# A change to a kernel

A Trainium2 kernel in raw Bass. Each change is traced through the code before it is run; then its result is given, and at the end why.

## The inputs

From the reference program:

~~~python
kernel_name = 'mk_hybrid_d1_jaxref_r8_c2da5f'
~~~

The reference program's inputs, by name, type and shape:

~~~text
L0_attn_a_x: float32 [16, 512, 128]
L0_attn_a_ln0_w: float32 [128]
L0_attn_a_ln0_b: float32 [128]
L0_attn_a_ln1_w: float32 [4, 128]
L0_attn_a_ln1_b: float32 [4, 128]
L0_attn_a_ln2_w: float32 [4, 128]
L0_attn_a_ln2_b: float32 [4, 128]
L0_attn_a_time_decay: float32 [4, 128]
L0_attn_a_time_first: float32 [4, 128]
L0_attn_a_tmk: float32 [4, 128]
L0_attn_a_tmv: float32 [4, 128]
L0_attn_a_tmr: float32 [4, 128]
L0_attn_a_Wk: float32 [4, 128, 128]
L0_attn_a_Wv: float32 [4, 128, 128]
L0_attn_a_Wr: float32 [4, 128, 128]
L0_attn_a_Wo: float32 [4, 128, 128]
L0_attn_a_cmk: float32 [4, 128]
L0_attn_a_cmr: float32 [4, 128]
L0_attn_a_Wck: float32 [4, 512, 128]
L0_attn_a_Wcv: float32 [4, 128, 512]
L0_attn_a_Wcr: float32 [4, 128, 128]
L0_attn_b_w_qkv: float32 [192, 128]
L0_attn_b_w_out: float32 [128, 64]
L0_attn_b_b_out: float32 [128]
L0_ffn_w_gate: float32 [352, 128]
L0_ffn_w_up: float32 [352, 128]
L0_ffn_w_down: float32 [128, 352]
~~~

## The kernel

This version passes the check below. Parts that the changes do not touch are left out, as marked.

~~~python
from contextlib import ExitStack
import concourse.bass as bass
from concourse import mybir
F32 = mybir.dt.float32
U32 = mybir.dt.uint32
I32 = mybir.dt.int32
ALU = mybir.AluOpType
ACT = mybir.ActivationFunctionType
AX = mybir.AxisListType.X
L, NB, T, C, F, I, D = 4, 16, 512, 128, 512, 352, 64
NT = T // 128
NR = L * NB
EPS = 1e-5
JUST_OVER_1 = 1.0 + 2.0 ** -22
SIXTH_UP, LEAST_UP = JUST_OVER_1 / 6.0, JUST_OVER_1 * 1e-12
# ... lines 16 to 23 stand in the diff
Q_G, Q_U, Q_D, NQ = 0, 384, 768, 1120
KC = [(0, 128), (128, 128), (256, 96)]
Q_AT = 58
FFN_AT = NR + 5
LN2_LAG = 6
# ... lines 29 to 31 left out
class Waits:
    def __init__(self, engine):
        self.engine, self.seen = engine, {}
    def wait_ge(self, semaphore, value):
        if value > self.seen.get(semaphore, 0):
            self.seen[semaphore] = value
            self.engine.wait_ge(semaphore, value)
class Steps:
    def __init__(self, semaphore):
        self.semaphore, self.n = semaphore, 0
    def next(self):
        self.n += 1
        return self.semaphore, 1
    def so_far(self):
        return self.semaphore, self.n
class Bank:
    def __init__(self, ap):
        self.ap, self.until = ap, (None, 0)
    def hand_over(self, semaphore, value):
        before, self.until = self.until, (semaphore, value)
        return before
def hybrid_program(nc, x_in, weights, vecs, rows, fp4w, qkv, wout, mask, ident, out):
    ctx = ExitStack()
    with ctx:
        def sb(name, shape, dt=F32):
            return ctx.enter_context(nc.sbuf_tensor(name, shape, dt))
        def ring(name, n, shape):
            return [sb(f"{name}{k}", shape) for k in range(n)]
        def sem(name):
            return ctx.enter_context(nc.semaphore("s_" + name))
        class Norm:
            def __init__(self, name, size, lag=0, beside=None):
                self.size, self.lag = size, lag
                self.stats, self.z = sem(name + "_stats"), sem(name + "_z")
                if beside:
                    self.nr, self.st2, self.rs2, at = beside.nr, beside.st2, beside.rs2, NT
                else:
                    self.nr, at = sem(name + "_nr"), 0
                    self.st2, self.rs2 = ring(name + "_st", size, [128, 2 * NT, 3]), ring(name + "_rs", size, [128, 3, 2 * NT])
                self.st, self.rs = [k[:, at:at + NT, :] for k in self.st2], [k[:, :, at:at + NT] for k in self.rs2]
# ... lines 72 to 78 left out
        capt, now = sb("capt", [128, L]), sb("now", [128, L])
# ... lines 80 to 89 left out
        mhalf = sb("mhalf", [128, 2 * NT])
        ps = ctx.enter_context(nc.psum_tensor("ps", [128, 8, 512], F32))
        bank = [Bank(ps[:, k, :]) for k in range(8)]
        bT, bK, bV, bO, bF0, bF1, bR, bKV = bank
        pT, pK, pV, pO, pF0, pF1, pR, pKV = [k.ap for k in bank]
        bT2, pT2 = bT, pT
        z1, z2 = ring("z1", 2, [128, T]), ring("z2", 2, [128, T])
# ... lines 97 to 106 stand in the diff
        big = sb("big", [128, 4, T])
# ... lines 108 to 114 stand in the diff
        lent_T, lent_O, lent_V, lent_X, lent_Y, lent_M = {}, {}, {}, {}, {}, {}
        az, ax, av = z2, xc, sr
        WE = big[:, 0:2, :].rearrange("p a (k c) -> p (a k) c", k=4)
        P, PT = [kf[1], big], [kf[2], kf[0]]
        bS, pS, bY, pY = [bF0, bF1, bR, bF0], [pF0, pF1, pR, pF0], [bT, bO, bT, bO], [pT, pO, pT, pO]
        xi = ring("xi", 2, [128, T])
        iz = xi
        xsc = ring("xsc", 2, [128, 2, 32])
        hsc, ham = ring("hsc", 2, [128, 2, 88]), ring("ham", 2, [128, 11, 9])
        wsc = sb("wsc", [128, 2, 70])
        sm = ring("sm", 2, [128, 3, NT])
        n_in, n_1 = Norm("in", 2), Norm("ln1", 3)
        n_2 = Norm("ln2", 3, LN2_LAG, n_1)
        n_f, n_a = Norm("ff", 2), Norm("at", 2)
        x_here = [sem(f"x_here{b}") for b in range(4)] + [sem(f"x_here{4 * b}_on") for b in range(1, 4)]
        w_here = [sem(f"w_here{l}") for l in range(L)]
# ... lines 131 to 146 stand in the diff
        sq_done = [sem("kfsq0"), sem("kfsq1")]
        cr_mm, cr_done, kv_mm, gate_done, x_done = [sem(k) for k in ("cr_mm", "cr", "kv_mm", "gate", "x")]
        q_steps, q_y, q_xq, q_turned, wg_done, wu_done, wd_done = [sem(k) for k in (
            "q_steps", "q_y", "q_xq", "q_turned", "wg", "wu", "wd")]
        aw_mm, aw_done = sem("aw_mm"), sem("aw")
        f_res, fx_am, fx_s, fx_ri, fx_y, fx_m, fx_t, fx_q, fx_xq, f_turned, fx_done = [sem(k) for k in (
            "f_res", "fx_am", "fx_s", "fx_ri", "fx_y", "fx_m", "fx_t", "fx_q", "fx_xq", "f_turned", "fx")]
        g_mm, u_mm, silu_done, hu_done, fh_am, fh_s, fh_ri = [sem(k) for k in (
            "g_mm", "u_mm", "silu", "hu", "fh_am", "fh_s", "fh_ri")]
        fh_y, fh_m, fh_t, fh_q, fh_xq = [[sem(f"{k}{half}") for half in range(2)] for k in ("fh_y", "fh_m", "fh_t", "fh_q", "fh_xq")]
        h_turned, hq_done = [[sem(f"{k}{n}") for n in range(3)] for k in ("h_turned", "hq")]
        fx_x, down_mm, f_x = sem("fx_x"), sem("down_mm"), sem("f_x")
        a_bias, a_turned, ax_done, ag_mm, av_mm, ag_done, av_done = [sem(k) for k in (
            "a_bias", "a_turned", "ax", "ag_mm", "av_mm", "ag", "av")]
        sim_mm, msk_done, amax_done, ap_done, ari_done, p_turned, pt_done, pv_mm, a_x = [sem(k) for k in (
# ... lines 162 to 164 left out
        to_toks = lambda k: row[:, k:k + 1, :].to_broadcast([128, NT, 128])
        blocks = lambda a: a.rearrange("p (k b) -> p k b", b=16)
        spread = lambda s, n: s.unsqueeze(2).to_broadcast([128, n, 16])
        w_of = lambda r, k: W[:, r // NB, k * 128:(k + 1) * 128]
        v_of = lambda r, k: vec[:, k, r // NB:r // NB + 1]
# ... lines 170 to 176 stand in the diff
            return t - FFN_AT if FFN_AT <= t < FFN_AT + NB else t - FFN2_AT + NB if FFN2_AT <= t < FFN2_AT + NB else None
        def att_job(t):
            return t - ATT_AT if ATT_AT <= t < ATT_AT + NB else None
        def vector():
            e = nc.vector
            w = Waits(e)
            def stats(g, n, src):
                w.wait_ge(g.nr, n + g.lag - g.size + 1)
                for k in range(NT // 2):
                    last = e.bn_stats(g.of(g.st, n)[:, 2 * k:2 * k + 2, :].rearrange("p a s -> p (a s)"),
                                      src[:, k * 256:(k + 1) * 256].rearrange("p (a c) -> p c a", a=2))
                last.then_inc(g.stats, 1)
            def prepare_vectors():
                w.wait_ge(small_here, 48)
                e.tensor_scalar(omt[:, :, :], vec[:, TMK:TMR + 1, :], -1.0, 1.0, ALU.mult, ALU.add).then_inc(vecs_done, 1)
                e.tensor_scalar(capt[:, :], vec[:, TF, :], -1.0, CAP, ALU.mult, ALU.add).then_inc(capt_done, 1)
                e.tensor_tensor(cw[:, :, :], vec[:, CMK:CMR + 1, :], vec[:, LN2W:LN2W + 1, :].to_broadcast([128, 2, L]), ALU.mult).then_inc(vecs_done, 1)
                e.tensor_tensor(cp[:, :, :], vec[:, CMK:CMR + 1, :], vec[:, LN2B:LN2B + 1, :].to_broadcast([128, 2, L]), ALU.mult).then_inc(vecs_done, 1)
                w.wait_ge(vecs_done, 3)
                e.tensor_tensor(cz[:, :, :], vec[:, LN2W:LN2W + 1, :].to_broadcast([128, 2, L]), cw[:, :, :], ALU.subtract).then_inc(vecs_done, 1)
                w.wait_ge(ew_done, 1)
                e.tensor_scalar(wneg[:, :], ew[:, :], -1.0, None, ALU.mult).then_inc(vecs_done, 1)
                w.wait_ge(capt_done, 1)
                e.tensor_tensor(capt[:, :], capt[:, :], ew[:, :], ALU.add).then_inc(vecs_done, 1)
                e.tensor_tensor(now[:, :], vec[:, TF, :], ew[:, :], ALU.subtract).then_inc(vecs_done, 1)
            def prepare(u):
                if u in (0, 4, 8, 12):
                    prepare_layer(u // 4)
# ... lines 205 to 211 stand in the diff
                    for k, (matrix, mix) in enumerate(((WK, TMK), (WV, TMV), (WR, TMR))):
                        e.tensor_scalar(WE[:, 2 * k, :], wk(matrix), vec[:, mix, 0:1], None, ALU.mult)
                        e.tensor_scalar(WE[:, 2 * k + 1, :], wk(matrix), omt[:, mix - TMK, 0:1], None, ALU.mult).then_inc(we_done, 1)
            def block_max(am, values):
                return e.tensor_reduce(am, values, AX, ALU.max, apply_absolute_value=True)
            def block_scale(s, am):
                return e.tensor_scalar(s, am, SIXTH_UP, LEAST_UP, ALU.mult, ALU.max)
# ... lines 219 to 227 left out
            def weights_rounded(u):
                if u == 0:
# ... lines 230 to 234 left out
                    e.tensor_scalar(qm, qm, 1.0, MAGIC, ALU.max, ALU.mult).then_inc(q_steps, 1)
                    w.wait_ge(q_steps, 5)
                    e.tensor_tensor(qt, qw, qm, ALU.add).then_inc(q_steps, 1)
                    w.wait_ge(q_steps, 6)
                    e.tensor_tensor(qt, qt, qm, ALU.subtract).then_inc(q_steps, 1)
            def init_stats(b):
                if 0 <= b < NB:
                    w.wait_ge(x_here[b if b < 4 else 3 + b // 4], 16 if b < 4 else 64)
                    stats(n_in, b, X[b])
            def init_affine(b):
                if 0 <= b < NB:
                    w.wait_ge(small_here, 48)
                    w.wait_ge(n_in.z, b + 1)
                    e.tensor_tensor(by_tok(iz[b % 2]), by_tok(iz[b % 2]), to_toks(0), ALU.mult).then_inc(in_x, 1)
                    w.wait_ge(in_x, 2 * b + 1)
                    e.tensor_tensor(by_tok(X[b]), by_tok(iz[b % 2]), to_toks(1), ALU.add).then_inc(in_x, 1)
            def bn1(r):
# ... lines 252 to 257 stand in the diff
                    w.wait_ge(dh1_done, r + 1 - EARLY)
                    e.scalar_tensor_tensor(out=xt[r % 2][:, :], in0=dh1[r % 2][:, :], scalar=v_of(r, TMK), in1=h1[r % 2][:, 0:T],
                                           op0=ALU.mult, op1=ALU.add).then_inc(xt_done, 1)
            def mix_rt(r):
                if EARLY <= r < NR:
                    w.wait_ge(r_mm, r - 2)
                    w.wait_ge(dh1_done, r + 1 - EARLY)
                    e.scalar_tensor_tensor(out=sr[r % 3][:, :], in0=dh1[r % 2][:, :], scalar=v_of(r, TMR), in1=h1[r % 2][:, 0:T],
                                           op0=ALU.mult, op1=ALU.add).then_inc(xr_done, 1)
            def mix_v(r):
                if EARLY <= r < NR:
                    w.wait_ge(v_mm, r - 1)
                    w.wait_ge(dh1_done, r + 1 - EARLY)
                    e.scalar_tensor_tensor(out=xv[r % 2][:, :], in0=dh1[r % 2][:, :], scalar=v_of(r, TMV), in1=h1[r % 2][:, 0:T],
                                           op0=ALU.mult, op1=ALU.add).then_inc(xv_done, 1)
            def scan_pp(r):
                if 0 <= r < NR:
                    w.wait_ge(vecs_done, VECS)
                    w.wait_ge(consts, PADS)
                    w.wait_ge(d_done, r - 1)
                    w.wait_ge(k_done, r + 1)
                    e.tensor_tensor_scan(pp[r % 2][:, 1:T + 1], col(wneg, r).to_broadcast([128, T]), pK[:, :], -1e38,
                                         ALU.add, ALU.max).then_inc(pp_done, 1)
            def sub_d(r):
                if 0 <= r < NR:
                    w.wait_ge(args_done, r - 1)
                    w.wait_ge(argr_done, r - 1)
# ... lines 285 to 331 stand in the diff
                    e.tensor_tensor(X[r % NB][:, :], X[r % NB][:, :], pO[:, :], ALU.add).then_inc(xa_done, 1)
            def bn2(r):
                if 0 <= r < NR:
                    w.wait_ge(xa_done, r + 1)
                    stats(n_2, r, X[r % NB])
            def mix_k(r):
                if 0 <= r < NR:
# ... lines 339 to 341 left out
                    e.scalar_tensor_tensor(out=xk[r % 2][:, :], in0=pT2[:, :], scalar=cw[:, 0, r // NB:r // NB + 1], in1=past[r % 2][:, 0, :],
                                           op0=ALU.mult, op1=ALU.add).then_inc(xm_done, 1)
            def mix_r(r):
                if 0 <= r < NR:
# ... lines 346 to 348 left out
                    e.scalar_tensor_tensor(out=xc[r % 2][:, :], in0=pT2[:, :], scalar=cw[:, 1, r // NB:r // NB + 1], in1=past[r % 2][:, 1, :],
                                           op0=ALU.mult, op1=ALU.add).then_inc(xm_done, 1)
            def gate(r):
                if 0 <= r < NR:
                    w.wait_ge(cr_done, r + 1)
                    w.wait_ge(kv_mm, r + 1)
                    e.scalar_tensor_tensor(out=cr[r % 2][:, :], in0=cr[r % 2][:, :], scalar=1.0, in1=pKV[:, :],
                                           op0=ALU.add, op1=ALU.mult).then_inc(gate_done, 1)
            def f_bn(n):
                if n in range(2 * NB):
                    w.wait_ge(f_res if n < NB else a_x, n % NB + 1)
                    stats(n_f, n, X[n % NB])
# ... lines 361 to 374 left out
            def fx_add(n):
                if n in range(2 * NB):
                    w.wait_ge(fx_m, n + 1)
                    e.scalar_tensor_tensor(out=fz[n % 3][:, 0:T], in0=pX[:, :], scalar=FLOOR, in1=fz[n % 3][:, 0:T],
                                           op0=ALU.max, op1=ALU.subtract).then_inc(fx_t, 1)
            def fx_sub(n):
                if n in range(2 * NB):
                    w.wait_ge(fx_t, n + 1)
                    e.scalar_tensor_tensor(out=fz[n % 3][:, 0:T], in0=pX[:, :], scalar=FLOOR, in1=fz[n % 3][:, 0:T],
                                           op0=ALU.max, op1=ALU.subtract).then_inc(fx_q, 1)
            def mul_up(n, j):
                if n in range(2 * NB):
# ... lines 387 to 391 left out
                    e.tensor_tensor(hh[n % 3][:, j * I:(j + 1) * I], th[i % 2][:, 0:I], pU[j % 2][:, 0:I],
                                    ALU.mult).then_inc(hu_done, 1)
# ... lines 394 to 408 left out
            def fh_add(n, k):
                if n in range(2 * NB):
                    w.wait_ge(fh_m[k], n + 1)
                    h = by_two(halves(hh[n % 3], k))
                    e.scalar_tensor_tensor(out=h, in0=pM, scalar=FLOOR, in1=h, op0=ALU.max, op1=ALU.subtract).then_inc(fh_t[k], 1)
            def fh_sub(n, k):
                if n in range(2 * NB):
                    w.wait_ge(fh_t[k], n + 1)
                    h = by_two(halves(hh[n % 3], k))
                    e.scalar_tensor_tensor(out=h, in0=pM, scalar=FLOOR, in1=h, op0=ALU.max, op1=ALU.subtract).then_inc(fh_q[k], 1)
            def a_bn(n):
                if n in range(NB):
                    w.wait_ge(f_x, n + 1)
                    stats(n_a, n, X[n])
            def a_mask(n, i):
                if n in range(NB):
# ... lines 425 to 427 left out
                    e.tensor_tensor(last, last, msk[:, :], ALU.add).then_inc(msk_done, 1)
# ... lines 429 to 438 left out
            def a_add(n):
                if n in range(NB):
# ... lines 441 to 443 left out
                    for j in range(NT):
                        last = e.scalar_tensor_tensor(
                            out=chunk(X[n], j), in0=chunk(pKV, j), scalar=sm[n % 2][:, 0, j:j + 1], in1=chunk(X[n], j),
                            op0=ALU.mult, op1=ALU.add)
                    last.then_inc(a_x, 1)
            prepare_vectors()
            for t in range(TICKS):
# ... lines 451 to 462 left out
                a_mask(att_job(t - 6), 3)
                a_max(att_job(t - 6), 3)
                a_inverse(att_job(t - 7))
                scan_pp(t - 5)
# ... lines 467 to 473 stand in the diff
                a_bn(att_job(t - 2))
                init_stats(t)
                a_add(att_job(t - 7))
# ... lines 477 to 482 stand in the diff
                mul_up(ffn_job(t - 5), 2)
                fx_scale(ffn_job(t - 2))
                mul_up(ffn_job(t - 5), 3)
                fh_sub(ffn_job(t - 6), 0)
# ... lines 487 to 490 left out
                mix_v(t - 5)
                fx_inverse(ffn_job(t - 2))
                prepare(t - 2)
                weights_rounded(t - Q_AT - 3)
# ... lines 495 to 501 stand in the diff
            e = nc.gpsimd
# ... lines 503 to 513 stand in the diff
                e.tensor_scalar(rs[:, 2, :], st[:, :, 2], scale / 128.0, eps, ALU.mult, ALU.add).then_inc(*own.next())
                e.tensor_scalar(rs[:, 1, :], st[:, :, 1], -1.0, None, ALU.mult)
                w.wait_ge(*own.so_far())
                e.tensor_tensor(rs[:, 0, :], rs[:, 2, :], mhalf[:, 0:k], ALU.pow).then_inc(*own.next())
                w.wait_ge(*own.so_far())
                e.tensor_tensor(rs[:, 1, :], rs[:, 1, :], rs[:, 0, :], ALU.mult).then_inc(done, 1)
            def rsqrt(g, n, scale=1.0, eps=EPS):
                w.wait_ge(g.z, n - g.size + 1)
                w.wait_ge(g.stats, n + 1)
                roots(g.of(g.rs, n), g.of(g.st, n), g.nr, scale, eps)
            def init_rsqrt(b):
                if 0 <= b < NB:
                    rsqrt(n_in, b, 1.0 + EPS, EPS * EPS)
            def weights_divided(u):
                if u == 0:
                    w.wait_ge(q_steps, 3)
                    e.tensor_tensor(blocks(qw), blocks(qw), spread(wsc[:, 0, :], NQ // 16), ALU.mult).then_inc(q_y, 1)
            def weights_scaled(u):
                if u == 0:
                    w.wait_ge(q_steps, 7)
                    e.tensor_tensor(blocks(qw), blocks(qt), spread(wsc[:, 1, :], NQ // 16), ALU.mult).then_inc(q_xq, 1)
# ... lines 535 to 547 stand in the diff
                for j in range(parts, NT):
                    last = e.tensor_scalar(chunk(dst, j), chunk(src, j), rs[:, 0, j:j + 1], rs[:, 1, j:j + 1], ALU.mult, ALU.add)
                last.then_inc(done, 1)
            def norm1_rest(r):
                if 0 <= r < NR:
                    w.wait_ge(turned1, r - 1)
                    normalise(n_1, r, X[r % NB], z1[r % 2], 3, z1_rest)
            def norm2_rest(r):
                if 0 <= r < NR:
                    w.wait_ge(turned2, r - 1)
                    normalise(n_2, r, X[r % NB], z2[r % 2], 2, z2_rest)
            def sub_dh1(r):
                if EARLY <= r < NR:
# ... lines 561 to 563 left out
                    w.wait_ge(h1_done, r + 1)
                    e.tensor_tensor(dh1[r % 2][:, :], h1[r % 2][:, 1:T + 1], h1[r % 2][:, 0:T], ALU.subtract).then_inc(dh1_done, 1)
            def arg_r(r):
                if 0 <= r < NR:
                    w.wait_ge(vecs_done, VECS)
# ... lines 569 to 580 stand in the diff
                    e.tensor_tensor(er[r % 2][:, :], er[r % 2][:, :], rc[r % 2][:, :], ALU.mult).then_inc(y_done, 1)
            def scaled_p(r):
                if 0 <= r < NR:
                    w.wait_ge(p_done, r + 1)
                    w.wait_ge(seed_done, r + 1)
                    e.tensor_tensor(p[r % 2][:, :], p[r % 2][:, :], rc[r % 2][:, :], ALU.mult).then_inc(ps_done, 1)
            def first_past(r):
                if 0 <= r < NR and r % NB < 2:
                    w.wait_ge(vecs_done, VECS)
                    w.wait_ge(xm_done, 2 * r - 2)
                    e.tensor_scalar(past[r % 2][:, :, 0:1], cp[:, :, r // NB:r // NB + 1], 1.0, 0.0, ALU.mult, ALU.add).then_inc(pads, 1)
            def add_xb(r):
                if 0 <= r < NR:
                    w.wait_ge(gate_done, r + 1)
                    e.tensor_tensor(X[r % NB][:, :], X[r % NB][:, :], cr[r % 2][:, :], ALU.add).then_inc(x_done, 1)
            def add_res(n):
                if n in range(NB):
                    w.wait_ge(x_done, NR - NB + n + 1)
                    w.wait_ge(xi_here[n % 2], 16 * (n // 2 + 1))
                    e.tensor_tensor(X[n][:, :], X[n][:, :], xi[n % 2][:, :], ALU.add).then_inc(f_res, 1)
# ... lines 601 to 603 left out
            def fx_divided(n):
                if n in range(2 * NB):
                    w.wait_ge(fx_ri, n + 1)
                    e.tensor_tensor(blocks(fz[n % 3][:, 0:T]), blocks(fz[n % 3][:, 0:T]), spread(xsc[n % 2][:, 0, :], 32),
                                    ALU.mult).then_inc(fx_y, 1)
            def fx_scaled(n):
                if n in range(2 * NB):
                    w.wait_ge(fx_q, n + 1)
                    e.tensor_tensor(blocks(fz[n % 3][:, 0:T]), blocks(fz[n % 3][:, 0:T]), spread(xsc[n % 2][:, 1, :], 32),
                                    ALU.mult).then_inc(fx_xq, 1)
            def fh_divided(n, k):
                if n in range(2 * NB):
                    w.wait_ge(fh_ri, n + 1)
                    h = blocks(halves(hh[n % 3], k))
                    e.tensor_tensor(h, h, spread(hsc[n % 2][:, 0, k * 44:(k + 1) * 44], 44), ALU.mult).then_inc(fh_y[k], 1)
            def fh_scaled(n, k):
                if n in range(2 * NB):
                    w.wait_ge(fh_q[k], n + 1)
                    h = blocks(halves(hh[n % 3], k))
                    e.tensor_tensor(h, h, spread(hsc[n % 2][:, 1, k * 44:(k + 1) * 44], 44), ALU.mult).then_inc(fh_xq[k], 1)
# ... lines 624 to 626 left out
            def add_bias(n):
                if n in range(NB):
                    w.wait_ge(n_a.z, n + 1)
                    e.tensor_tensor(by_tok(X[n]), by_tok(X[n]), to_toks(2), ALU.add).then_inc(a_bias, 1)
            constants()
            for t in range(TICKS):
                sub_dh1(t - 6)
                add_res(ffn_job(t + 4))
                mul_y(t - 9)
                weights_divided(t - Q_AT - 2)
                a_rsqrt(att_job(t - 5))
# ... lines 638 to 648 stand in the diff
                rsqrts(t - 4)
                norm1_rest(t - 4)
                norm2_rest(t - 10)
                init_rsqrt(t - 2)
                fh_divided(ffn_job(t - 8), 1)
                f_rsqrt(ffn_job(t - 2))
                weights_scaled(t - Q_AT - 5)
        def scalar():
            e = nc.scalar
            w = Waits(e)
            def normalise(g, n, src, dst, parts=NT):
                rs = g.of(g.rs, n)
                w.wait_ge(g.nr, n + g.lag + 1)
                for j in range(parts):
                    last = e.activation(chunk(dst, j), chunk(src, j), ACT.Identity, bias=rs[:, 1, j:j + 1],
                                        scale=rs[:, 0, j:j + 1])
                last.then_inc(g.z, 1)
            def prepare_vectors():
                w.wait_ge(small_here, 48)
                e.activation(ew[:, :], vec[:, TD, :], ACT.Exp).then_inc(ew_done, 1)
            def weights_kept():
                for n, (dst, scale, done) in enumerate(((WG, 1.0, wg_done), (WU, 1.0, wu_done))):
                    w.wait_ge(q_turned, n + 1)
                    e.activation(dst[:, :], pT[:, 0:I], ACT.Copy, scale=scale).then_inc(done, 1)
                w.wait_ge(q_turned, 3)
                for n, (o, k) in enumerate(KC):
                    last = e.activation(WD[0:k, n, :], pT[0:k, o:o + 128], ACT.Copy)
                last.then_inc(wd_done, 1)
            def folded_kept():
                w.wait_ge(aw_mm, 1)
                e.activation(AW[:, :, :], pT[:, 0:256].rearrange("p (a b) -> p a b", a=2), ACT.Copy).then_inc(aw_done, 1)
            def init_z(b):
                if 0 <= b < NB:
                    w.wait_ge(in_x, 2 * b - 2)
# ... lines 683 to 687 left out
            def norm1(r):
                if 0 <= r < NR:
                    w.wait_ge(turned1, r - 1)
                    normalise(n_1, r, X[r % NB], z1[r % 2], 3)
            def keep_h1(r):
                if 0 <= r < NR:
                    w.wait_ge(consts, PADS)
                    for early_use in (k_done, v_mm, r_mm):
# ... lines 696 to 701 left out
                    e.activation(h1[r % 2][:, 1:T + 1], pT[:, :], ACT.Identity, bias=v_of(r, LN1B),
                                 scale=v_of(r, LN1W)).then_inc(h1_done, 1)
            def tanh_r(r):
                if 0 <= r < NR:
                    w.wait_ge(*lent_V[r])
                    w.wait_ge(r_mm, r + 1)
                    e.activation(pV[:, :], pR[:, :], ACT.Tanh, scale=0.5).then_inc(sr_done, 1)
# ... lines 709 to 728 stand in the diff
                    w.wait_ge(argr_done, r + 1)
                    e.activation(er[r % 2][:, :], er[r % 2][:, :], ACT.Exp, bias=col(now, r)).then_inc(er_done, 1)
# ... lines 731 to 744 stand in the diff
                    normalise(n_2, r, X[r % NB], z2[r % 2], 2)
            def keep_past(r):
                if 0 <= r < NR:
                    w.wait_ge(vecs_done, VECS)
                    w.wait_ge(xm_done, 2 * r - 2)
                    w.wait_ge(turned2, r + 1)
                    for k in range(2):
                        last = e.activation(past[r % 2][:, k, 1:T], pT2[:, 0:T - 1], ACT.Identity, bias=v_of(r, LN2B),
                                            scale=cz[:, k, r // NB:r // NB + 1])
                    last.then_inc(past_done, 1)
            def relu(r, f):
                if 0 <= r < NR:
                    w.wait_ge(kv_mm, r - 2)
                    w.wait_ge(kf_mm[f], r + 1)
                    e.activation(kf[r % 3][:, f, :], (pF0, pF1)[f % 2][:, :], ACT.Relu).then_inc(relu_done[f], 1)
            def square(r, k):
                if 0 <= r < NR:
# ... lines 762 to 764 left out
                    e.activation(both, both, ACT.Square).then_inc(sq_done[k], 1)
            def tanh_c(r):
                if 0 <= r < NR:
                    w.wait_ge(x_done, r - 1)
                    w.wait_ge(cr_mm, r + 1)
                    e.activation(cr[r % 2][:, :], pR[:, :], ACT.Tanh, scale=0.5).then_inc(cr_done, 1)
# ... lines 771 to 779 left out
            def keep_fx(n):
                if n in range(2 * NB):
                    w.wait_ge(argr_done, NR)
                    w.wait_ge(args_done, NR)
                    w.wait_ge(u_mm, NT * n - NT)
                    w.wait_ge(f_turned, n + 1)
                    e.activation(fx[n % 2][:, :], pT[:, :], ACT.Copy).then_inc(fx_done, 1)
            def silu(n, j):
                if n in range(2 * NB):
                    i = NT * n + j
                    w.wait_ge(rwkv_done, NR)
# ... lines 791 to 793 left out
            def fx_magic(n):
                if n in range(2 * NB):
                    w.wait_ge(*lent_X[n])
                    w.wait_ge(fx_y, n + 1)
                    e.activation(pX[:, :], fz[n % 3][:, 0:T], ACT.Abs, scale=STEP).then_inc(fx_m, 1)
            def fh_magic(n, k):
                if n in range(2 * NB):
# ... lines 801 to 803 left out
                    e.activation(pM, by_two(halves(hh[n % 3], k)), ACT.Abs, scale=STEP).then_inc(fh_m[k], 1)
            def keep_hq(n, i):
                if n in range(2 * NB):
                    o, k = KC[i]
                    w.wait_ge(kv_mm, NR)
                    w.wait_ge(aa_done, NR)
                    w.wait_ge(bb_done, NR)
                    w.wait_ge(down_mm, n - 1)
                    w.wait_ge(h_turned[i], n + 1)
                    e.activation(hq[n % 2][i][0:k, :], (pT, pO, pV)[i][0:k, :], ACT.Copy).then_inc(hq_done[i], 1)
# ... lines 814 to 906 left out
        def tensor():
# ... lines 908 to 913 left out
            def weights_turned():
                w.wait_ge(q_xq, 1)
                for n, (off, done) in enumerate(((Q_G, wg_done), (Q_U, wu_done))):
                    w.wait_ge(*bT.hand_over(done, 1))
                    for o, k in KC:
                        last = e.transpose(pT[:, o:o + k], qw[0:k, off + o:off + o + 128], idn[0:k, 0:k])
                    last.then_inc(q_turned, 1)
                w.wait_ge(*bT.hand_over(wd_done, 1))
                for o, k in KC:
                    last = e.transpose(pT[0:k, o:o + 128], qw[:, Q_D + o:Q_D + o + k], idn[:, :])
                last.then_inc(q_turned, 1)
            def folded():
                w.wait_ge(att_here, 48)
                w.wait_ge(*bT.hand_over(aw_done, 1))
                e.matmul(pT[:, 0:128], wqkv[:, 0, :], wqkv[:, 1, :], start=True, stop=True)
                e.matmul(pT[:, 128:256], wqkv[:, 2, :], wo_s[:, :], start=True, stop=True).then_inc(aw_mm, 1)
# ... lines 930 to 933 left out
            def turn1(r):
                if 0 <= r < NR:
                    w.wait_ge(small_here, 48)
                    w.wait_ge(*bT.hand_over(h1_done, r + 1))
                    w.wait_ge(n_1.z, r + 1)
                    w.wait_ge(z1_rest, r + 1)
                    turn(pT, z1[r % 2], turned1)
            def keys(r):
                if 0 <= r < NR:
                    w.wait_ge(*bK.hand_over(d_done, r + 1))
                    w.wait_ge(w_here[r // NB], 16)
                    if r < EARLY:
                        w.wait_ge(we_done, 1)
                        w.wait_ge(h1_done, r + 1)
                        e.matmul(pK[:, :], WE[:, 0, :], h1[r % 2][:, 1:T + 1], start=True, stop=False)
                        e.matmul(pK[:, :], WE[:, 1, :], h1[r % 2][:, 0:T], start=False, stop=True).then_inc(k_done, 1)
                    else:
                        w.wait_ge(xt_done, r + 1 - EARLY)
# ... lines 952 to 958 stand in the diff
                        w.wait_ge(h1_done, r + 1)
                        e.matmul(pV[:, :], WE[:, 2, :], h1[r % 2][:, 1:T + 1], start=True, stop=False)
                        e.matmul(pV[:, :], WE[:, 3, :], h1[r % 2][:, 0:T], start=False, stop=True).then_inc(v_mm, 1)
                    else:
                        w.wait_ge(xv_done, r + 1 - EARLY)
                        e.matmul(pV[:, :], w_of(r, WV), xv[r % 2][:, :], start=True, stop=True).then_inc(v_mm, 1)
            def receptance(r):
                if 0 <= r < NR:
                    w.wait_ge(*bR.hand_over(sr_done, r + 1))
                    if r < EARLY:
                        w.wait_ge(we_done, 3)
                        w.wait_ge(h1_done, r + 1)
                        e.matmul(pR[:, :], WE[:, 4, :], h1[r % 2][:, 1:T + 1], start=True, stop=False)
                        e.matmul(pR[:, :], WE[:, 5, :], h1[r % 2][:, 0:T], start=False, stop=True).then_inc(r_mm, 1)
# ... lines 973 to 975 left out
            def lend_T(r):
                if 0 <= r < NR:
                    lent_T[r] = bT.hand_over(aa_done, r + 1)
            def lend_V(r):
                if 0 <= r < NR:
                    lent_V[r] = bV.hand_over(p_done, r + 1)
            def lend_O(r):
                if 0 <= r < NR:
                    lent_O[r] = bO.hand_over(rwkv_done, r + 1)
            def output(r):
                if 0 <= r < NR:
                    w.wait_ge(*bO.hand_over(xa_done, r + 1))
                    w.wait_ge(rwkv_done, r + 1)
                    w.wait_ge(w_mixed, W_OPS * (r // NB + 1))
                    for j in range(NT):
                        last = e.matmul(chunk(pO, j), chunk(rc[r % 2], j), w_of(r, WO), start=True, stop=True)
                    last.then_inc(wo_mm, 1)
            def turn2(r):
                if 0 <= r < NR:
                    w.wait_ge(*bT2.hand_over(xm_done, 2 * r + 2))
                    w.wait_ge(n_2.z, r + 1)
                    w.wait_ge(z2_rest, r + 1)
                    turn(pT2, z2[r % 2], turned2)
            def ff_keys(r, f):
                if 0 <= r < NR:
                    w.wait_ge(xm_done, 2 * r + 1)
                    w.wait_ge(*(bF0, bF1)[f % 2].hand_over(relu_done[f], r + 1))
                    e.matmul((pF0, pF1)[f % 2][:, :], w_of(r, WCK + f), xk[r % 2][:, :], start=True, stop=True).then_inc(kf_mm[f], 1)
            def ff_gate(r):
                if 0 <= r < NR:
                    w.wait_ge(*bR.hand_over(cr_done, r + 1))
# ... lines 1007 to 1010 left out
            def ff_values(r, half):
                if 0 <= r < NR:
                    if half == 0:
                        w.wait_ge(*bKV.hand_over(gate_done, r + 1))
                    w.wait_ge(sq_done[half], r + 1)
                    w.wait_ge(w_mixed, W_OPS * (r // NB + 1))
# ... lines 1017 to 1022 left out
            def f_turn(n):
                if n in range(2 * NB):
                    w.wait_ge(*bT.hand_over(fx_done, n + 1))
                    w.wait_ge(fx_xq, n + 1)
                    turn(pT, fz[n % 3], f_turned)
# ... lines 1028 to 1036 left out
            def f_gate(n, j):
                if n in range(2 * NB):
                    w.wait_ge(wg_done, 1)
                    w.wait_ge(*bG[j % 2].hand_over(silu_done, NT * n + j + 1))
                    w.wait_ge(fx_done, n + 1)
                    e.matmul(pG[j % 2][:, 0:I], chunk(fx[n % 2], j), WG[:, :], start=True, stop=True).then_inc(g_mm, 1)
            def f_up(n, j):
                if n in range(2 * NB):
                    w.wait_ge(wu_done, 1)
                    w.wait_ge(*bU[j % 2].hand_over(hu_done, NT * n + j + 1))
# ... lines 1047 to 1217 left out
~~~

## The check

Each version is built for the chip and then run in the instruction-level simulator with its race detector on. The run must end, and the outputs must be finite and agree with the reference within bounds. A version can fail by a data race, a semaphore race, a deadlock, NaN or inf, wrong values, a read of memory that it has not written, or a refusal by the build. The simulator fills memory that was never written with NaN and refuses most reads of bytes that still belong to an earlier tile.

## Change 1, to the kernel above

~~~diff
--- before.py
+++ after.py
@@ -16,8 +16,8 @@
 MAGIC = 1.5 * 2.0 ** 22
 STEP, FLOOR = 2.0 ** 22, 1.25 * 2.0 ** 22
 LN2 = 0.6931471805599453
-SEED = LN2 * (127.0 - 0.04367744889921346)
-CUBIC, LEAD = 0.9991106956842978, 1.000889996847986
+SEED = LN2 * 0.5 * (127.0 - 0.048852061236122075)
+VERTEX, REST, LEAD = 1.4972871244454433, 0.7471212163971999, 1.0056154043227372
 CAP, BIG = 30.0, 3.0e38
 WK, WV, WR, WO, WCK, WCR, WCV, NW = 0, 1, 2, 3, 4, 8, 9, 13
 LN1W, LN1B, LN2W, LN2B, TD, TF, TMK, TMV, TMR, CMK, CMR, NV = range(12)
@@ -97,10 +97,9 @@
         h1 = ring("h1", 2, [128, T + 1])
         sr, p = ring("sr", 3, [128, T]), ring("p", 2, [128, T])
         xv = ring("xv", 2, [128, T])
-        pp, ab = ring("pp", 2, [128, T + 1]), ring("ab", 2, [128, 2, T + 1])
-        dd, ed, now_sum = ring("d", 2, [128, T]), ring("ed", 2, [128, T]), ring("now", 2, [128, 4, T])
-        ek, er, rv = [[k[:, n, :] for k in now_sum] for n in (0, 2, 3)]
-        rc, ag = [ring(k, 2, [128, T]) for k in ("rc", "ag")]
+        pp, aa, bb = [ring(k, 2, [128, T + 1]) for k in ("pp", "aa", "bb")]
+        dd, ed, er = ring("d", 2, [128, T]), ring("ed", 2, [128, 2, T]), ring("er", 2, [128, T])
+        s1, rv, rc, ag = [ring(k, 2, [128, T]) for k in ("s1", "rv", "rc", "ag")]
         dh1, past = ring("dh1", 2, [128, T]), ring("past", 2, [128, 2, T])
         xt, xk, xc, cr = [ring(k, 2, [128, T]) for k in ("xt", "xk", "xc", "cr")]
         kf = ring("kf", 3, [128, 4, T])
@@ -108,7 +107,7 @@
         Wl = [W[:, l, :] for l in range(L)]
         hh = [Wl[k][:, 0:NT * I] for k in range(3)]
         qw, qm, qt = Wl[0][:, 0:NQ], Wl[1][:, 0:NQ], Wl[2][:, 0:NQ]
-        hq = [[Wl[3][:, k * T:(k + 1) * T] for k in range(3)], [ed[0], ed[1], ek[0]]]
+        hq = [[Wl[3][:, k * T:(k + 1) * T] for k in range(3)], [ed[0][:, 0, :], ed[0][:, 1, :], ed[1][:, 0, :]]]
         fz, fx, th = z1 + [h1[0][:, 0:T]], dd, er
         bX, pX, bG, pG, bU, pU = bK, pK, [bV, bF0], [pV, pF0], [bO, bF1], [pO, pF1]
         pM = ps[:, 6:8, 0:I]
@@ -131,16 +130,16 @@
         small_here, att_here, fp4_here, stored = sem("small_here"), sem("att_here"), sem("fp4_here"), sem("stored")
         xi_here = [sem("xi_here0"), sem("xi_here1")]
         consts, ew_done, vecs_done, w_mixed, we_done = [sem(k) for k in ("consts", "ew", "vecs", "w_mixed", "we")]
-        in_x, capt_done = sem("in_x"), sem("capt")
+        in_x, capt_done, ready = sem("in_x"), sem("capt"), sem("ready")
         z2_rest = sem("z2_rest")
         z1_rest = sem("z1_rest")
         turned1, h1_done, dh1_done, xt_done, xr_done, xv_done, k_done, v_mm, r_mm, sr_done = [sem(k) for k in (
             "turned1", "h1", "dh1", "xt", "xr", "xv", "k", "v_mm", "r_mm", "sr")]
         pp_done, d_done, args_done, argr_done, ed_done, ek_done, er_done = [sem(k) for k in (
             "pp", "d", "args", "argr", "ed", "ek", "er")]
-        vs_done, bb_done, aa_done, nd_done, seed_done, y_done, ps_done, sq1_done = [sem(k) for k in (
-            "vs", "bb", "aa", "nd", "seed", "y", "ps", "sq1")]
-        u_done, p_done, rwkv_done = [sem(k) for k in ("u", "gated", "rwkv")]
+        rv_done, s1_done, bb_done, aa_done, den_done, seed_done, y_done, ps_done, sq1_done = [sem(k) for k in (
+            "rv", "s1", "bb", "aa", "den", "seed", "y", "ps", "sq1")]
+        num_done, p_done, rwkv_done, den2_done = [sem(k) for k in ("num", "gated", "rwkv", "den2")]
         wo_mm, xa_done, turned2, past_done, pads, xm_done = [sem(k) for k in (
             "wo_mm", "xa", "turned2", "past", "pads", "xm")]
         kf_mm, relu_done = [[sem(f"{k}{f}") for f in range(4)] for k in ("kf_mm", "relu")]
@@ -170,7 +169,7 @@
         col = lambda a, r: a[:, r // NB:r // NB + 1]
         halves = lambda a, k: a[:, k * 2 * I:(k + 1) * 2 * I]
         by_two = lambda a: a.rearrange("p (a b) -> p a b", a=2)
-        PADS = 1 + 6
+        PADS = 1 + 8
         W_OPS = 2
         VECS = 7
         def ffn_job(t):
@@ -205,7 +204,7 @@
             def prepare_layer(l):
                 wk = lambda k, n=1: W[:, l, k * 128:(k + n) * 128]
                 w.wait_ge(w_here[l], 16)
-                e.tensor_scalar(wk(WO), wk(WO), -0.5 * LEAD, None, ALU.mult).then_inc(w_mixed, 1)
+                e.tensor_scalar(wk(WO), wk(WO), 0.5 * LEAD, None, ALU.mult).then_inc(w_mixed, 1)
                 e.tensor_scalar(wk(WCV, 4), wk(WCV, 4), 0.5, None, ALU.mult).then_inc(w_mixed, 1)
                 if l == 0:
                     w.wait_ge(vecs_done, 1)
@@ -252,6 +251,18 @@
                 if 0 <= r < NR:
                     w.wait_ge(in_x if r < NB else x_done, 2 * r + 2 if r < NB else r - NB + 1)
                     stats(n_1, r, X[r % NB])
+            def variances(s):
+                if 0 <= s < NR + LN2_LAG:
+                    lo, hi = 0 if s < NR else NT, 2 * NT if s >= LN2_LAG else NT
+                    rs, st = n_1.rs2[s % 3][:, :, lo:hi], n_1.st2[s % 3][:, lo:hi, :]
+                    w.wait_ge(n_1.z, min(s - 2, NR))
+                    w.wait_ge(z1_rest, min(s - 2, NR))
+                    w.wait_ge(n_2.z, s - LN2_LAG - 2)
+                    w.wait_ge(z2_rest, s - LN2_LAG - 2)
+                    w.wait_ge(n_1.stats, min(s + 1, NR))
+                    w.wait_ge(n_2.stats, s - LN2_LAG + 1)
+                    e.tensor_scalar(rs[:, 1, :], st[:, :, 1], -1.0, None, ALU.mult)
+                    e.tensor_scalar(rs[:, 2, :], st[:, :, 2], 1.0 / 128.0, EPS, ALU.mult, ALU.add).then_inc(ready, 1)
             def mix_t(r):
                 if EARLY <= r < NR:
                     w.wait_ge(k_done, r - 1)
@@ -285,47 +296,45 @@
                     w.wait_ge(pp_done, r + 1)
                     e.scalar_tensor_tensor(out=dd[r % 2][:, :], in0=pK[:, :], scalar=col(ew, r), in1=pp[r % 2][:, 0:T],
                                            op0=ALU.add, op1=ALU.subtract).then_inc(d_done, 1)
-            def mul_vs(r):
+            def mul_rv(r):
                 if 0 <= r < NR:
                     w.wait_ge(er_done, r + 1)
+                    w.wait_ge(v_mm, r + 1)
+                    w.wait_ge(p_done, r - 1)
+                    e.tensor_tensor(rv[r % 2][:, :], er[r % 2][:, :], pV[:, :], ALU.mult).then_inc(rv_done, 1)
+            def mul_s1(r):
+                if 0 <= r < NR:
                     w.wait_ge(ek_done, r + 1)
                     w.wait_ge(v_mm, r + 1)
-                    w.wait_ge(p_done, r - 1)
                     w.wait_ge(aa_done, r - 1)
-                    e.tensor_tensor(now_sum[r % 2][:, 1::2, :], now_sum[r % 2][:, 0::2, :],
-                                    pV.unsqueeze(1).to_broadcast([128, 2, T]), ALU.mult).then_inc(vs_done, 1)
+                    e.tensor_tensor(s1[r % 2][:, :], ed[r % 2][:, 1, :], pV[:, :], ALU.mult).then_inc(s1_done, 1)
             def scan_bb(r):
                 if 0 <= r < NR:
-                    w.wait_ge(consts, PADS)
-                    w.wait_ge(nd_done, r - 1)
+                    w.wait_ge(den_done, r - 1)
+                    w.wait_ge(ek_done, r + 1)
                     w.wait_ge(ed_done, r + 1)
-                    w.wait_ge(ek_done, r + 1)
-                    e.tensor_tensor_scan(ab[r % 2][:, 0, 1:T + 1], pT[:, :], ek[r % 2], 0.0, ALU.mult, ALU.add).then_inc(bb_done, 1)
+                    e.tensor_tensor_scan(bb[r % 2][:, 1:T + 1], pT[:, :], ed[r % 2][:, 1, :], 0.0,
+                                         ALU.mult, ALU.add).then_inc(bb_done, 1)
             def scan_aa(r):
                 if 0 <= r < NR:
-                    w.wait_ge(consts, PADS)
-                    w.wait_ge(nd_done, r - 1)
+                    w.wait_ge(num_done, r - 1)
                     w.wait_ge(ed_done, r + 1)
-                    w.wait_ge(vs_done, r + 1)
-                    e.tensor_tensor_scan(ab[r % 2][:, 1, 1:T + 1], pT[:, :], now_sum[r % 2][:, 1, :], 0.0, ALU.mult, ALU.add).then_inc(aa_done, 1)
-            def mul_u(r):
-                if 0 <= r < NR:
-                    w.wait_ge(sq1_done, r + 1)
-                    w.wait_ge(ps_done, r + 1)
-                    e.scalar_tensor_tensor(out=pO[:, :], in0=pO[:, :], scalar=CUBIC, in1=p[r % 2][:, :],
-                                           op0=ALU.add, op1=ALU.mult).then_inc(u_done, 1)
+                    w.wait_ge(s1_done, r + 1)
+                    e.tensor_tensor_scan(aa[r % 2][:, 1:T + 1], pT[:, :], s1[r % 2][:, :], 0.0,
+                                         ALU.mult, ALU.add).then_inc(aa_done, 1)
             def gated(r):
                 if 0 <= r < NR:
-                    w.wait_ge(u_done, r - 1)
+                    w.wait_ge(rwkv_done, r - 1)
                     w.wait_ge(sr_done, r + 1)
-                    w.wait_ge(nd_done, r + 1)
+                    w.wait_ge(num_done, r + 1)
                     e.scalar_tensor_tensor(out=p[r % 2][:, :], in0=pV[:, :], scalar=1.0, in1=rv[r % 2][:, :],
                                            op0=ALU.add, op1=ALU.mult).then_inc(p_done, 1)
             def rwkv(r):
                 if 0 <= r < NR:
-                    w.wait_ge(u_done, r + 1)
-                    e.scalar_tensor_tensor(out=rc[r % 2][:, :], in0=er[r % 2][:, :], scalar=2.0, in1=pO[:, :],
-                                           op0=ALU.subtract, op1=ALU.mult).then_inc(rwkv_done, 1)
+                    w.wait_ge(sq1_done, r + 1)
+                    w.wait_ge(ps_done, r + 1)
+                    e.scalar_tensor_tensor(out=rc[r % 2][:, :], in0=pO[:, :], scalar=REST, in1=p[r % 2][:, :],
+                                           op0=ALU.add, op1=ALU.mult).then_inc(rwkv_done, 1)
             def add_xa(r):
                 if 0 <= r < NR:
                     w.wait_ge(wo_mm, r + 1)
@@ -467,7 +476,6 @@
                 mul_up(ffn_job(t - 5), 0)
                 gated(t - 6)
                 sub_d(t - 5)
-                mul_u(t - 7)
                 bn2(t - 8)
                 rwkv(t - 7)
                 fx_max(ffn_job(t - 2))
@@ -477,6 +485,7 @@
                 fx_add(ffn_job(t - 3))
                 mul_up(ffn_job(t - 5), 1)
                 fx_sub(ffn_job(t - 3))
+                variances(t - 2)
                 mix_t(t - 4)
                 fh_add(ffn_job(t - 6), 0)
                 init_affine(t - 1)
@@ -495,7 +504,8 @@
                 fh_scale(ffn_job(t - 5))
                 mix_r(t - 9)
                 fh_add(ffn_job(t - 6), 1)
-                mul_vs(t - 5)
+                mul_rv(t - 5)
+                mul_s1(t - 5)
                 fh_inverse(ffn_job(t - 5))
                 a_mask(att_job(t - 5), 0)
         def gpsimd():
@@ -503,11 +513,9 @@
             w, own = Waits(e), Steps(sem("gpsimd_steps"))
             def constants():
                 e.memset(mhalf[:, :], -0.5).then_inc(consts, 1)
-                for bufs, value in ((h1, 0.0), (pp, -1e38)):
+                for bufs, value in ((h1, 0.0), (pp, -1e38), (aa, 0.0), (bb, 0.0)):
                     for k in bufs:
                         e.memset(k[:, 0:1], value).then_inc(consts, 1)
-                for k in ab:
-                    e.memset(k[:, :, 0:1], 0.0).then_inc(consts, 1)
             def roots(rs, st, done, scale=1.0, eps=EPS):
                 k = st.shape[1]
                 w.wait_ge(consts, PADS)
@@ -535,13 +543,12 @@
             def rsqrts(s):
                 if 0 <= s < NR + LN2_LAG:
                     lo, hi = 0 if s < NR else NT, 2 * NT if s >= LN2_LAG else NT
-                    w.wait_ge(n_1.z, min(s - 2, NR))
-                    w.wait_ge(z1_rest, min(s - 2, NR))
-                    w.wait_ge(n_2.z, s - LN2_LAG - 2)
-                    w.wait_ge(z2_rest, s - LN2_LAG - 2)
-                    w.wait_ge(n_1.stats, min(s + 1, NR))
-                    w.wait_ge(n_2.stats, s - LN2_LAG + 1)
-                    roots(n_1.rs2[s % 3][:, :, lo:hi], n_1.st2[s % 3][:, lo:hi, :], n_1.nr)
+                    rs = n_1.rs2[s % 3][:, :, lo:hi]
+                    w.wait_ge(consts, PADS)
+                    w.wait_ge(ready, s + 1)
+                    e.tensor_tensor(rs[:, 0, :], rs[:, 2, :], mhalf[:, 0:hi - lo], ALU.pow).then_inc(*own.next())
+                    w.wait_ge(*own.so_far())
+                    e.tensor_tensor(rs[:, 1, :], rs[:, 1, :], rs[:, 0, :], ALU.mult).then_inc(n_1.nr, 1)
             def normalise(g, n, src, dst, parts, done):
                 rs = g.of(g.rs, n)
                 w.wait_ge(g.nr, n + g.lag + 1)
@@ -569,12 +576,16 @@
                     w.wait_ge(rwkv_done, r - 1)
                     w.wait_ge(d_done, r + 1)
                     e.tensor_scalar(er[r % 2][:, :], dd[r % 2][:, :], col(capt, r), -BIG, ALU.min, ALU.max).then_inc(argr_done, 1)
-            def add_nd(r):
-                if 0 <= r < NR:
-                    w.wait_ge(vs_done, r + 1)
+            def add_den(r):
+                if 0 <= r < NR:
+                    w.wait_ge(rv_done, r + 1)
                     w.wait_ge(bb_done, r + 1)
+                    e.tensor_tensor(er[r % 2][:, :], er[r % 2][:, :], bb[r % 2][:, 0:T], ALU.add).then_inc(den_done, 1)
+            def add_num(r):
+                if 0 <= r < NR:
+                    w.wait_ge(rv_done, r + 1)
                     w.wait_ge(aa_done, r + 1)
-                    e.tensor_tensor(now_sum[r % 2][:, 2:4, :], now_sum[r % 2][:, 2:4, :], ab[r % 2][:, :, 0:T], ALU.add).then_inc(nd_done, 1)
+                    e.tensor_tensor(rv[r % 2][:, :], rv[r % 2][:, :], aa[r % 2][:, 0:T], ALU.add).then_inc(num_done, 1)
             def mul_y(r):
                 if 0 <= r < NR:
                     w.wait_ge(seed_done, r + 1)
@@ -638,11 +649,12 @@
                 fh_scaled(ffn_job(t - 9), 0)
                 scaled_p(t - 9)
                 add_bias(att_job(t - 8))
+                add_num(t - 8)
                 fx_scaled(ffn_job(t - 6))
                 fx_divided(ffn_job(t - 5))
                 fh_divided(ffn_job(t - 8), 0)
                 fh_scaled(ffn_job(t - 9), 1)
-                add_nd(t - 8)
+                add_den(t - 8)
                 add_xb(t - 14)
                 first_past(t - 11)
                 arg_r(t - 7)
@@ -709,20 +721,20 @@
             def args(r):
                 if 0 <= r < NR:
                     w.wait_ge(vecs_done, VECS)
-                    w.wait_ge(vs_done, r - 1)
+                    w.wait_ge(s1_done, r - 1)
                     w.wait_ge(bb_done, r - 1)
                     w.wait_ge(d_done, r + 1)
-                    e.activation(ed[r % 2][:, :], dd[r % 2][:, :], ACT.Relu)
-                    e.activation(ek[r % 2][:, :], dd[r % 2][:, :], ACT.Relu, scale=-1.0).then_inc(args_done, 1)
+                    e.activation(ed[r % 2][:, 0, :], dd[r % 2][:, :], ACT.Relu)
+                    e.activation(ed[r % 2][:, 1, :], dd[r % 2][:, :], ACT.Relu, scale=-1.0).then_inc(args_done, 1)
             def exp_d(r):
                 if 0 <= r < NR:
                     w.wait_ge(*lent_T[r])
                     w.wait_ge(args_done, r + 1)
-                    e.activation(pT[:, :], ed[r % 2][:, :], ACT.Exp, scale=-1.0).then_inc(ed_done, 1)
+                    e.activation(pT[:, :], ed[r % 2][:, 0, :], ACT.Exp, scale=-1.0).then_inc(ed_done, 1)
             def exp_k(r):
                 if 0 <= r < NR:
                     w.wait_ge(args_done, r + 1)
-                    e.activation(ek[r % 2][:, :], ek[r % 2][:, :], ACT.Exp, scale=-1.0).then_inc(ek_done, 1)
+                    e.activation(ed[r % 2][:, 1, :], ed[r % 2][:, 1, :], ACT.Exp, scale=-1.0).then_inc(ek_done, 1)
             def exp_r(r):
                 if 0 <= r < NR:
                     w.wait_ge(vecs_done, VECS)
@@ -731,14 +743,16 @@
             def seeds(r):
                 if 0 <= r < NR:
                     w.wait_ge(wo_mm, r - 1)
-                    w.wait_ge(nd_done, r + 1)
-                    e.activation(rc[r % 2][:, :], er[r % 2][:, :].bitcast(I32), ACT.Exp, bias=SEED,
-                                 scale=-LN2 / 2.0 ** 23).then_inc(seed_done, 1)
+                    w.wait_ge(den_done, r + 1)
+                    e.activation(rc[r % 2][:, :], er[r % 2][:, :], ACT.Square).then_inc(den2_done, 1)
+                    w.wait_ge(den2_done, r + 1)
+                    e.activation(rc[r % 2][:, :], rc[r % 2][:, :].bitcast(I32), ACT.Exp, bias=SEED,
+                                 scale=-LN2 / 2.0 ** 24).then_inc(seed_done, 1)
             def square_1(r):
                 if 0 <= r < NR:
                     w.wait_ge(*lent_O[r])
                     w.wait_ge(y_done, r + 1)
-                    e.activation(pO[:, :], er[r % 2][:, :], ACT.Square, bias=-1.0).then_inc(sq1_done, 1)
+                    e.activation(pO[:, :], er[r % 2][:, :], ACT.Square, bias=-VERTEX).then_inc(sq1_done, 1)
             def norm2(r):
                 if 0 <= r < NR:
                     w.wait_ge(turned2, r - 1)
@@ -952,7 +966,7 @@
                         e.matmul(pK[:, :], w_of(r, WK), xt[r % 2][:, :], start=True, stop=True).then_inc(k_done, 1)
             def values(r):
                 if 0 <= r < NR:
-                    w.wait_ge(*bV.hand_over(vs_done, r + 1))
+                    w.wait_ge(*bV.hand_over(s1_done, r + 1))
                     w.wait_ge(w_here[r // NB], 16)
                     if r < EARLY:
                         w.wait_ge(we_done, 2)
~~~

### Trace

1. Hunks in order.
- Constants: `SEED`, `VERTEX`, `REST`, `LEAD` replace the cubic set.
- Buffers: `ab` and `now_sum` become `aa`, `bb`, `ed` [128,2,T], `er`, `s1`, `rv`.
- `hq[1]` is re-aliased onto `ed`.
- Semaphores: `vs`, `nd`, `u` go; `ready`, `rv`, `s1`, `den`, `num`, `den2` come.
- `PADS` becomes 9, and `WO` scaling loses its minus sign.
- VectorE: `variances` is new; `mul_vs` splits in two; scans write `aa`/`bb`; `mul_u` goes; `gated` and `rwkv` change.
- GpSimd: memsets, `rsqrts`, `add_den`, `add_num`.
- ScalarE: `args`, exps, `seeds` (two activations), `square_1`.
- TensorE: `values` hands bV over on `s1_done`.

2. Space. Before, d+ed+now+rc+ag took 2+2+8+2+2 = 16 T-rows. After, d 2, ed 4, er 2, s1/rv/rc/ag 8 = 16. `ab` was 4·513 words and `aa`+`bb` are 4·513. Growth in words is zero. Semaphores grow by three net.

3. Pads. Memset increments: mhalf 1, h1 2, pp 2, aa 2, bb 2 = 9 = `PADS`. The scans drop their `consts` wait. Do they need it? They write columns 1..T and seed from 0.0, so column 0 is untouched. Its reader, `add_den`/`add_num`, is on GpSimd, where `rsqrts` already did `w.wait_ge(consts, PADS)` (rsqrts(0) at tick 4, add_den(0) at tick 8). Covered.

4. Arithmetic. `seeds` squares den, reads the bits, and applies exp(SEED − ln2·bits/2^24). With bits/2^23 = 127 + log2(den²) − δ, δ in 0..0.086, the seed is 2^(0.5(δ−0.04885))/den, so y = den·seed lies in about 0.983..1.013. Then (y−1.49729)²+0.74712 at y=1 is 0.24730+0.74712 = 0.99442; times LEAD 1.005615 this is 1.0000. The slope is −0.99457, times LEAD ≈ −1.0001, and the second derivative is 2·LEAD, so 1/y is matched to roughly 1e-6. The old form (y−2)·(...) was negative and needed −0.5; the new one is positive and takes +0.5. Signs agree.

5. Does den² overflow? At column 0, dd ≈ 1e38 is capped by `capt`, and with bias `now` the exponent is at most CAP = 30, so er ≤ 1e13 and den² about 1e26. Elsewhere bb carries a max-normalised term of about 1, so den² is not 0. Finite.

6. er and rv. `arg_r(r)` waits `rwkv_done r-1`. The last reader of er(r−2) is `square_1`, and `rwkv` waits `sq1_done`. `mul_rv` reads er and `add_den` waits `rv_done r+1` before rewriting it. `mul_rv(r)` overwrites rv(r−2) after `p_done r-1`, and `gated` had waited `num_done`. For r=2: p_done ≥ 1 means gated(0) finished. No gap.

7. pV. `values` hands over `(s1_done, r+1)`, though `mul_rv` also reads pV. Is that read ordered before `tanh_r` writes? VectorE issues mul_rv(t-5) directly before mul_s1(t-5). The Trainium skill's PSUM page calls the VectorE queue strict FIFO, and its vector page has an op start after the earlier one's pipeline drains, so the s1 increment follows mul_rv's read. That page denies only same-engine data visibility, and here there is no dependence between the two.

8. s1, ed, aa, bb. `mul_s1(r)` waits `aa_done r-1`, the last reader of s1(r−2). `args(r)` waits `s1_done r-1` and `bb_done r-1`, the two outside readers of ed[:,1]; ed[:,0] is read by `exp_d`, and bb_done follows ed_done. `scan_bb` waits `den_done r-1`, `scan_aa` waits `num_done r-1`. pT is released by aa_done as before; the scan call lines are left out but unaltered.

9. p, rc, pO. `gated(r)` waits `rwkv_done r-1`, the last reader of p(r−2). `seeds(r)` waits `wo_mm r-1`, then `den2_done` before its in-place second pass. `rwkv(r)` rewrites rc after `ps_done` and `sq1_done` (which implies y_done), so both readers of the seed are finished. pO is written by `square_1` after lent_O and read by `rwkv`, the handed-over condition.

10. `variances(s)`, the moved work. st: each branch waits `stats` min(s+1,NR) and s−5. s=0: lo..hi = 0..4, stats ≥ 1. s=10: 0..8, n_1.stats ≥ 11, n_2.stats ≥ 5. s=69: 4..8, n_1.stats ≥ 64, n_2.stats ≥ 64. The rs overwrite needs slot s−3 free: z and z1_rest ≥ s−2, and n_2.z ≥ s−8, whose norm2(s−9) waited nr ≥ s−2. GpSimd's pow and multiply on that slot are therefore over. `stats` still waits nr, which now implies ready. In `rsqrts`, `ready ≥ s+1` carries all these waits, and the unmarked row-1 write precedes the marked row-2 write on the FIFO engine. The row-0 result has its `own` wait.

11. Can `variances(t-2)` deadlock? Vector tick s+2 holds gated(s−4) earlier, which needs add_num(s−4) in GpSimd tick s+4, so GpSimd ticks through s+3 are over. Those include rsqrts(s−1), fed by variances(s−1) at vector tick s+1. Hence norm1_rest(s−3) (tick s+1) and norm2_rest(s−9) (tick s+1) are complete. n_1.z for s−3 is implied by scan_pp(s−3) earlier in tick s+2; n_2.z for s−9 by mix_r(s−8) at tick s+1. bn2(t-8) = s−6 stands before it in the tick. The bn1 call line is left out; it must precede variances in its tick or run in an earlier one.

12. GpSimd order: arg_r(r) at tick r+7 follows add_num(r−1) and add_den(r−1), needing mul_rv(r−1) at vector tick r+4; mul_rv(r) at vector tick r+5 then gets er_done. No cycle.

13. Operands. mul_rv, mul_s1, the scans and rwkv each have a single PSUM input. GpSimd touches SBUF only. `bias=-VERTEX` is a float immediate in the same form as the earlier `bias=SEED`; how the builder holds it is not printed.

14. Tail aliases: `hq[1]` on ed is written after aa_done NR and bb_done NR, covering mul_s1 and scan_bb. `th`=er waits rwkv_done NR; `fx`=dd waits args and argr. All hold.

15. No fault surfaced. The riskiest new access is variances' overwrite of rs2, closed by `w.wait_ge(n_2.z, s - LN2_LAG - 2)` and its three companions. The residual risk is the unseen bn1 position and the new float bias. The forecast is a pass.

Verdict before the run: it passes the check (chance of passing: 83 in 100).

### Result

The version passed the check.

## Why change 1 passed

A near version deadlocked:

~~~text
DeadlockException: Deadlock detected!
simulate(): machine quiescent with 14 timeline(s) still parked — deadlock:
  Core 0: DVE waits for PL, PL waits for DVE.
  Core 0: DVE is stuck at I-6392 (TensorScalarPtr, kernel.py:330): s_num (Sem167) is 0 and must be >= 1. PL I-11959 (TensorTensor, kernel.py:588) would add 1, but comes 10 instructions after I-11943, where PL is stuck; 63 more instructions would add to it.
  Core 0: PL is stuck at I-11943 (TensorTensor, kernel.py:549): s_ready (Sem138) is 3 and must be >= 4. DVE I-6402 (TensorScalarPtr, kernel.py:26
~~~

From that version to this one:

~~~diff
--- before.py
+++ after.py
@@ -486,5 +486,5 @@
                 mul_up(ffn_job(t - 5), 1)
                 fx_sub(ffn_job(t - 3))
-                variances(t - 3)
+                variances(t - 2)
                 mix_t(t - 4)
                 fh_add(ffn_job(t - 6), 0)
~~~

The tightest place is the tick at which `variances` runs. `rsqrts(s)` now blocks on `w.wait_ge(ready, s + 1)`, while VectorE can stall in `gated(t - 6)`, which stands before `variances` in the tick and needs `num_done` from GpSimd.

The near version, with `variances(t - 3)`, closes that ring. At vector tick 6, `gated(0)` waits for `s_num` >= 1 (I-6392). The increment is `add_num(0)` (I-11959), issued in GpSimd tick 8. GpSimd is held earlier, at `rsqrts(3)` of tick 7 (I-11943), with `s_ready` 3 where 4 is needed. The fourth increment is `variances(3)`, behind `gated(0)` in vector tick 6; it is likely the truncated I-6402.

With `variances(t - 2)`, `variances(3)` runs in vector tick 5, ahead of `gated(0)`. The next pair is tight too: `variances(4)` is behind `gated(0)` in tick 6, but `rsqrts(4)` is in GpSimd tick 8, where `add_num(t - 8)` is called before `rsqrts(t - 4)`, so `add_num(0)` goes first. The old kernel computed both rows inside `roots` on GpSimd, so this edge did not exist.

The deciding rule comes from the code and the message: no engine may wait for an increment queued behind a wait for an increment that it issues itself only after its own wait.

The trace in hindsight. The forecast was right. Step 11 decided it: it placed `gated(s−4)` in vector tick s+2 and `add_num(s−4)` in GpSimd tick s+4, the two ends of the near version's ring. It used them only to clear the overwrite waits and never stated that `add_num` precedes `rsqrts(s)` within GpSimd tick s+4; step 15 then ranked the `rs2` overwrite as riskiest instead of this placement.

Step 4 is false in one figure: "times LEAD ≈ −1.0001"; 0.994574 times 1.005615 is 1.00016, so −1.0002. Step 7 overstates the drain rule: the same page says that a next op that is not held starts earlier, and by that page's model `mul_s1`, whose operands start in the same quadrant as those of `mul_rv`, is not held; what remains for the order of the two reads of pV is the in-order queue.

Steps 11 and 15 left the `bn1` call open because its line is left out, and step 13 left open `bias=-VERTEX`; the result settles both for build and simulator. A chip run is not run.

To carry over. When work moves to another engine's queue and a new semaphore joins the two, write out which calls precede the increment and which precede the wait in each tick, and check that the opposite dependence (here `num_done`) is issued before the new wait.
